# A change to a kernel

A Trainium2 kernel in Tile for eight cores. Each change is traced through the code before it is run; then its result is given, and at the end why.

## The inputs

From the reference program:

~~~python
kernel_name = 'mk_adj_resnorm_d2_adj_r2_ab6372'
~~~

The reference program's inputs, by name, type and shape, before any split over the cores:

~~~text
x: bfloat16 [16, 512, 256]
adj: bfloat16 [16, 512, 512]
nodemask: bfloat16 [16, 512]
L0_gnn_W1: bfloat16 [512, 256]
L0_gnn_b1: bfloat16 [512]
L0_gnn_gamma: bfloat16 [512]
L0_gnn_beta: bfloat16 [512]
L0_gnn_W2: bfloat16 [256, 512]
L0_gnn_b2: bfloat16 [256]
L1_gnn_Wqk: bfloat16 [256, 512]
L1_gnn_Wv: bfloat16 [256, 256]
~~~

## The kernel

This version passes the check below. Lines that stand in the diff are not repeated here, as marked.

~~~python
from concourse import bass, mybir
from concourse.libnrt import PhysicalAddress, logical_to_physical_core_id, get_dma_mask_from_physical
from concourse.masks import make_identity
BF = mybir.dt.bfloat16
F32 = mybir.dt.float32
OP = mybir.AluOpType
ACT = mybir.ActivationFunctionType
# ... lines 8 to 13 stand in the diff
        "x": (s8, None, None),
        "adj": (s8, None, None),
        "nodemask": (s8, None),
    }
def kernel(tc, ins, outs):
    nc = tc.nc
    x_d, adj_d, mask_d = ins["x"], ins["adj"], ins["nodemask"]
    W1_d, b1_d, gam_d, bet_d = ins["L0_gnn_W1"], ins["L0_gnn_b1"], ins["L0_gnn_gamma"], ins["L0_gnn_beta"]
    W2_d, b2_d = ins["L0_gnn_W2"], ins["L0_gnn_b2"]
    Wqk_d, Wv_d = ins["L1_gnn_Wqk"], ins["L1_gnn_Wv"]
# ... lines 24 to 34 stand in the diff
        make_identity(nc, ident[:])
        identf = cp.tile([128, 128], F32, name="identf")
        make_identity(nc, identf[:])
        onesb = cp.tile([128, 128], BF, name="onesb")
        nc.vector.memset(onesb[:], 1.0)
        onesf = cp.tile([128, 128], F32, name="onesf")
        nc.vector.memset(onesf[:], 1.0)
        epsc = cp.tile([128, 1], F32, name="epsc")
        nc.vector.memset(epsc[:], LN_EPS)
# ... lines 44 to 53 stand in the diff
        Wvn = cp.tile([128, 2, 256], BF, name="Wvn")
        b1c = cp.tile([128, 4], BF, name="b1c")
# ... lines 56 to 327 stand in the diff
                rank = arm.logical % 8
                base = arm.logical - rank
# ... lines 330 to 347 stand in the diff
                    if rank == 0:
                        tot = sum(bin(get_dma_mask_from_physical(ph[q], ph[0])).count("1") for q in range(1, 8))
                        if n == 0:
                            cc.wait_entry_barrier(synchronizes=[recv[0][:], recv[1][:]])
                        ov = out_d[:, :, :].rearrange("(r s) (p t) d -> s p r (t d)", s=2, t=4)[n]
                        nc.sync.dma_start(out=ov[:, 0, :], in_=outb[n][:].rearrange("p t d -> p (t d)"))
                        cc.wait_inc(cc.sems[n], tot, acquire=[recv[n][:]])
                        nc.sync.dma_start(out=ov[:, 1:8, :], in_=recv[n][:, 1:8, :])
                    else:
                        pa = PhysicalAddress.from_phys(ph[0], node_id=node)
                        cc.remote_dma(recv[n][:, rank, :], outb[n][:].rearrange("p t d -> p (t d)"), remote_sem=cc.sems[n],
                                      pid=pa.pnc, routing_id=pa.rid, dma_engine_mask=get_dma_mask_from_physical(arm.pa.phys, ph[0]))
                arms(body)
~~~

## The check

Each version is built for the chip and then run in the instruction-level simulator with its race detector on. The run must end, and the outputs must be finite and agree with the reference within bounds. A version can fail by a data race, a semaphore race, a deadlock, NaN or inf, wrong values, a read of memory that it has not written, or a refusal by the build. The simulator fills memory that was never written with NaN and refuses most reads of bytes that still belong to an earlier tile. Tile gives a tile its slot at its first write; tiles of one tag take their slots in the order in which the code first writes them, while other ready work may be reordered; a deadlock over slots is found when the kernel is built.

## Change 1, to the kernel above

~~~diff
--- before.py
+++ after.py
@@ -8,6 +8,83 @@
 AX = mybir.AxisListType
 LN_EPS = 1e-5
 NS = 2
+class _Plan:
+    BANKS = 8
+    XLAT = 0.2
+    def __init__(self):
+        self.ops = []
+    def add(self, name, variants, reads=(), writes=(), ps=(), hold=False, bias=0.0):
+        self.ops.append(dict(name=name, var=variants, reads=tuple(reads), writes=tuple(writes), ps=tuple(ps), hold=hold, bias=bias))
+    def order(self, free, avail):
+        ops = self.ops
+        writers, users = {}, {}
+        for i, o in enumerate(ops):
+            for k in o["writes"]:
+                writers.setdefault(k, []).append(i)
+            for v in o["ps"]:
+                users.setdefault(v, []).append(i)
+        deps, succ = [], [[] for _ in ops]
+        for i, o in enumerate(ops):
+            d = set()
+            for k in o["reads"]:
+                if k not in avail:
+                    d.update(j for j in writers[k] if j != i)
+            deps.append(d)
+            for j in d:
+                succ[j].append(i)
+        prio = [None] * len(ops)
+        def rank(i):
+            if prio[i] is None:
+                cost = min(c for c, _ in ops[i]["var"].values())
+                prio[i] = cost + max([rank(j) + self.XLAT for j in succ[i]], default=0.0)
+            return prio[i]
+        for i in range(len(ops)):
+            rank(i)
+        prio = [p + o["bias"] for p, o in zip(prio, ops)]
+        end, eng_of, bank_of = {}, {}, {}
+        bank_free = [0.0] * self.BANKS
+        left = {v: len(u) for v, u in users.items()}
+        todo = set(range(len(ops)))
+        out = []
+        while todo:
+            cand = []
+            for i in todo:
+                if any(j in todo for j in deps[i]):
+                    continue
+                o = ops[i]
+                bank_t = 0.0
+                need = [v for v in o["ps"] if v not in bank_of]
+                if need:
+                    idle = sorted(t for t in bank_free if t is not None)
+                    if len(idle) < len(need) + (2 if o["hold"] else 0):
+                        continue
+                    bank_t = idle[len(need) - 1] + self.XLAT
+                base = max([avail[k] for k in o["reads"] if k in avail], default=0.0)
+                best = None
+                for e, (c, fn) in o["var"].items():
+                    t = max(free[e], bank_t, base)
+                    for j in deps[i]:
+                        lat = 0.0 if (e == "PE" and eng_of[j] == "PE") else (0.13 if eng_of[j] == e else self.XLAT)
+                        t = max(t, end[j] + lat)
+                    if best is None or t + c < best[1]:
+                        best = (t, t + c, e, fn)
+                cand.append((best[0], -prio[i], i, best, need))
+            assert cand, "no instruction can start: PSUM banks are all held"
+            t0 = min(c[0] for c in cand)
+            st, _, i, best, need = min((c for c in cand if c[0] <= t0 + 0.1), key=lambda c: (c[1], c[0]))
+            for v in need:
+                b = min((x for x in range(self.BANKS) if bank_free[x] is not None), key=lambda x: bank_free[x])
+                bank_free[b] = None
+                bank_of[v] = b
+            end[i], eng_of[i] = best[1], best[2]
+            free[best[2]] = best[1]
+            todo.discard(i)
+            for v in ops[i]["ps"]:
+                left[v] -= 1
+                if left[v] == 0:
+                    bank_free[bank_of[v]] = max(end[j] for j in users[v])
+            out.append((best[0], ops[i], best[2], best[3], {v: bank_of[v] for v in need}))
+        return out
 def input_shard_spec():
     s8 = ("core_a", "core_b", "hbm")
     return {
@@ -24,11 +101,10 @@
     out_d = outs[0]
     with (
         tc.sbuf_pool(name="const", bufs=1) as cp,
-        tc.sbuf_pool(name="work", bufs=1) as wp,
-        tc.psum_pool(name="ps", bufs=6) as pp,
-        tc.psum_pool(name="psv", bufs=2) as pv,
+        tc.psum_pool(name="ps", bufs=1) as pp,
     ):
         nc.scalar.preload_act_table_set("natural_log_exp_and_others")
+        E = mybir.EngineType
         warm = cp.tile([128, 512], BF, name="warm")
         nc.vector.memset(warm[:], 0.0)
         ident = cp.tile([128, 128], BF, name="ident")
@@ -44,10 +120,11 @@
         adj_t, x_t, w_t, m_t, mB_t = [], [], [], [], []
         for n in range(NS):
             adj_t.append(cp.tile([128, 4, 512], BF, name=f"adj{n}"))
-            x_t.append(cp.tile([128, 4, 256], BF, name=f"x{n}"))
+            x_t.append(cp.tile([128, 4, 258], BF, name=f"x{n}"))
             w_t.append(cp.tile([128, 4], BF, name=f"w{n}"))
             m_t.append(cp.tile([128, 4], BF, name=f"m{n}"))
             mB_t.append(cp.tile([128, 512], BF, name=f"mB{n}"))
+            nc.vector.memset(x_t[n][:, :, 256:258], 1.0)
         W1n = cp.tile([128, 4, 256], BF, name="W1n")
         W2n = cp.tile([128, 2, 512], BF, name="W2n")
         Wqkn = cp.tile([128, 2, 512], BF, name="Wqkn")
@@ -56,272 +133,285 @@
         gamB = cp.tile([128, 512], BF, name="gamB")
         betB = cp.tile([128, 512], BF, name="betB")
         b2B = cp.tile([128, 256], BF, name="b2B")
+        avail = {}
+        lane = [9.75]
+        def load(eng, dst, src, key, us):
+            eng.dma_start(out=dst, in_=src)
+            lane[0] += us
+            avail[key] = lane[0] + 0.95
         def rows(ap):
             return ap.rearrange("(p t) d -> p t d", t=4)
-        def load_adj(n):
-            src = rows(adj_d[n])
-            nc.sync.dma_start(out=adj_t[n][:, 0:2, :], in_=src[:, 0:2, :])
-            nc.scalar.dma_start(out=adj_t[n][:, 2:4, :], in_=src[:, 2:4, :])
-        load_adj(0)
-        load_adj(1)
-        nc.gpsimd.dma_start(out=w_t[0][:], in_=adj_d[0, 0, :].rearrange("(p k) -> p k", k=4))
-        nc.gpsimd.dma_start(out=w_t[1][:], in_=adj_d[1, 0, :].rearrange("(p k) -> p k", k=4))
-        nc.gpsimd.dma_start(out=b1c[:], in_=b1_d[:].rearrange("(p t) -> p t", t=4))
-        nc.sync.dma_start(out=W1n[:], in_=rows(W1_d[:, :]))
-        nc.sync.dma_start(out=x_t[0][:], in_=rows(x_d[0]))
-        nc.sync.dma_start(out=x_t[1][:], in_=rows(x_d[1]))
-        nc.sync.dma_start(out=W2n[:], in_=W2_d[:, :].rearrange("(o p) h -> p o h", p=128))
-        nc.sync.dma_start(out=gamB[:], in_=gam_d[:].partition_broadcast(128))
-        nc.sync.dma_start(out=betB[:], in_=bet_d[:].partition_broadcast(128))
-        nc.sync.dma_start(out=b2B[:], in_=b2_d[:].partition_broadcast(128))
-        nc.sync.dma_start(out=Wqkn[:], in_=Wqk_d[:, :].rearrange("(o p) a -> p o a", p=128))
-        nc.sync.dma_start(out=Wvn[:], in_=Wv_d[:, :].rearrange("(o p) a -> p o a", p=128))
         for n in range(NS):
-            nc.sync.dma_start(out=mB_t[n][:], in_=mask_d[n].partition_broadcast(128))
-            nc.sync.dma_start(out=m_t[n][:], in_=mask_d[n].rearrange("(p t) -> p t", t=4))
+            for h in range(2):
+                load((nc.sync, nc.scalar)[h], adj_t[n][:, 2 * h:2 * h + 2, :], rows(adj_d[n])[:, 2 * h:2 * h + 2, :], f"adj{n}.{h}", 0.78)
+            load(nc.gpsimd, w_t[n][:], adj_d[n, 0, :].rearrange("(p k) -> p k", k=4), f"w{n}", 0.06)
+            load(nc.sync, x_t[n][:, :, 0:256], rows(x_d[n]), f"x{n}", 0.8)
+        load(nc.gpsimd, b1c[:], b1_d[:].rearrange("(p t) -> p t", t=4), "b1c", 0.06)
+        load(nc.sync, W1n[:], rows(W1_d[:, :]), "W1n", 0.8)
+        load(nc.sync, W2n[:], W2_d[:, :].rearrange("(o p) h -> p o h", p=128), "W2n", 0.8)
+        load(nc.sync, gamB[:], gam_d[:].partition_broadcast(128), "gamB", 0.4)
+        load(nc.sync, betB[:], bet_d[:].partition_broadcast(128), "betB", 0.4)
+        load(nc.sync, b2B[:], b2_d[:].partition_broadcast(128), "b2B", 0.2)
+        load(nc.sync, Wqkn[:], Wqk_d[:, :].rearrange("(o p) a -> p o a", p=128), "Wqkn", 0.8)
+        load(nc.sync, Wvn[:], Wv_d[:, :].rearrange("(o p) a -> p o a", p=128), "Wvn", 0.4)
+        for n in range(NS):
+            load(nc.sync, mB_t[n][:], mask_d[n].partition_broadcast(128), f"mB{n}", 0.4)
+            load(nc.sync, m_t[n][:], mask_d[n].rearrange("(p t) -> p t", t=4), f"m{n}", 0.06)
+        plan = _Plan()
+        PS, vt_kind = {}, {}
+        wtile = pp.tile([128, 512], F32, name="warmps", tag="b7")
+        V, S, G, PE = nc.vector, nc.scalar, nc.gpsimd, nc.tensor
+        def bank(name, dt=F32):
+            vt_kind[name] = ([128, 512] if dt == F32 else [128, 1024], dt)
+            return name
+        def tp(vt, pairs):
+            def f():
+                for col, src in pairs:
+                    PE.transpose(PS[vt][:, col:col + 128], src, ident[:])
+            return f
+        def mm(vt, items):
+            def f():
+                for col, w, terms in items:
+                    for i, (l, r) in enumerate(terms):
+                        PE.matmul(PS[vt][:, col:col + w], lhsT=l, rhs=r, start=(i == 0), stop=(i == len(terms) - 1))
+            return f
+        def pe_cost(items):
+            return sum(len(t) * max(0.027, w * 0.00047) for _, w, t in items)
+        def add_tp(name, vt, pairs, reads, writes=(), bias=0.0):
+            plan.add(name, {"PE": (len(pairs) * 0.06, tp(vt, pairs))}, reads, (vt,) + tuple(writes), (vt,), bias=bias)
+        def add_mm(name, vt, items, reads, hold=False, bias=0.0):
+            plan.add(name, {"PE": (pe_cost(items), mm(vt, items))}, reads, (vt + ":" + name,), (vt,), hold=hold, bias=bias)
+        def add(name, variants, reads, writes, ps=(), bias=0.0):
+            plan.add(name, variants, reads, writes, ps, bias=bias)
         W1T = cp.tile([128, 2, 512], BF, name="W1T")
         W2cT = cp.tile([128, 4, 256], BF, name="W2cT")
         Mm = cp.tile([128, 2, 256], BF, name="Mm")
         tB = cp.tile([128, 256], F32, name="tB")
         b1f = cp.tile([128, 4], F32, name="b1f")
-        def pst():
-            return pp.tile([128, 1024], BF, name="tr", tag="mm")
-        def psf():
-            return pp.tile([128, 512], F32, name="mm", tag="mm")
-        def transposes(dst_ps, pairs):
-            for col, src in pairs:
-                nc.tensor.transpose(dst_ps[:, col:col + 128], src, ident[:])
-        def prep_w1():
-            ps = pst()
-            transposes(ps, [(kd * 512 + t * 128, W1n[:, t, kd * 128:(kd + 1) * 128]) for kd in range(2) for t in range(4)])
-            nc.vector.tensor_copy(W1T[:].rearrange("p a b -> p (a b)"), ps[:])
-            nc.vector.tensor_copy(b1f[:], b1c[:])
         W2g = cp.tile([128, 2, 512], F32, name="W2g")
         W2c = cp.tile([128, 2, 512], BF, name="W2c")
         junk = cp.tile([128, 512], BF, name="junk")
         w2s = cp.tile([128, 8], F32, name="w2sm")
-        def prep_w2a():
-            for o in range(2):
-                nc.vector.scalar_tensor_tensor(W2g[:, o, :], W2n[:, o, :], 1.0, gamB[:], OP.mult, OP.mult, accum_out=w2s[:, o:o + 1])
-                nc.vector.scalar_tensor_tensor(junk[:], W2n[:, o, :], 1.0, betB[:], OP.mult, OP.mult, accum_out=w2s[:, 2 + o:3 + o])
-            nc.vector.tensor_scalar_mul(w2s[:, 4:6], w2s[:, 0:2], 1.0 / 512)
-            for o in range(2):
-                nc.vector.tensor_scalar(W2c[:, o, :], W2g[:, o, :], w2s[:, 4 + o:5 + o], None, OP.subtract)
-        def prep_w2b():
-            ps = pst()
-            W2cv = W2c[:].rearrange("p o (q t) -> p o t q", t=4)
-            transposes(ps, [(t * 256 + o * 128, W2cv[:, o, t, :]) for t in range(4) for o in range(2)])
-            nc.scalar.copy(W2cT[:].rearrange("p a b -> p (a b)"), ps[:])
-            dg = cp.tile([128, 2, 128], F32, name="tdg")
-            tps = psf()
-            for o in range(2):
-                nc.gpsimd.tensor_scalar(dg[:, o, :], identf[:], w2s[:, 2 + o:3 + o], 1.0, OP.mult, OP.mult)
-                nc.tensor.matmul(tps[:, o * 128:(o + 1) * 128], lhsT=onesf[:], rhs=dg[:, o, :], start=True, stop=True)
-            nc.scalar.copy(tB[:], tps[:, 0:256])
+        dg = cp.tile([128, 2, 128], F32, name="tdg")
         WT = cp.tile([128, 4, 256], BF, name="WT")
-        def prep_ma():
-            ps = pst()
-            transposes(ps, [(ab * 256 + o * 128, Wqkn[:, o, ab * 128:(ab + 1) * 128]) for ab in range(4) for o in range(2)])
-            nc.scalar.copy(WT[:].rearrange("p a b -> p (a b)"), ps[:])
-        def prep_mb():
-            mp = psf()
-            for o in range(2):
-                for a in range(2):
-                    nc.tensor.matmul(mp[:, o * 256:(o + 1) * 256], lhsT=WT[:, a, o * 128:(o + 1) * 128], rhs=WT[:, 2 + a, :], start=(a == 0), stop=(a == 1))
-            nc.scalar.copy(Mm[:].rearrange("p a b -> p (a b)"), mp[:])
+        vt = bank("pW1", BF)
+        add_tp("trW1", vt, [(kd * 512 + t * 128, W1n[:, t, kd * 128:(kd + 1) * 128]) for kd in range(2) for t in range(4)], ["W1n"])
+        add("W1T", {"DVE": (0.6, lambda: V.tensor_copy(W1T[:].rearrange("p a b -> p (a b)"), PS["pW1"][:])),
+                    "ACT": (0.9, lambda: S.copy(W1T[:].rearrange("p a b -> p (a b)"), PS["pW1"][:]))}, [vt], ["W1T"], [vt])
+        add("b1f", {"DVE": (0.07, lambda: V.tensor_copy(b1f[:], b1c[:]))}, ["b1c"], ["b1f"])
+        for o in range(2):
+            add(f"W2g{o}", {"DVE": (0.6, lambda o=o: V.scalar_tensor_tensor(W2g[:, o, :], W2n[:, o, :], 1.0, gamB[:], OP.mult, OP.mult, accum_out=w2s[:, o:o + 1]))},
+                ["W2n", "gamB"], [f"W2g{o}"])
+            add(f"W2b{o}", {"DVE": (0.6, lambda o=o: V.scalar_tensor_tensor(junk[:], W2n[:, o, :], 1.0, betB[:], OP.mult, OP.mult, accum_out=w2s[:, 2 + o:3 + o]))},
+                ["W2n", "betB"], [f"W2b{o}"])
+            add(f"W2m{o}", {"DVE": (0.07, lambda o=o: V.tensor_scalar_mul(w2s[:, 4 + o:5 + o], w2s[:, o:o + 1], 1.0 / 512))}, [f"W2g{o}"], [f"W2m{o}"])
+            add(f"W2c{o}", {"DVE": (0.4, lambda o=o: V.tensor_scalar(W2c[:, o, :], W2g[:, o, :], w2s[:, 4 + o:5 + o], None, OP.subtract))}, [f"W2m{o}"], [f"W2c{o}"])
+            add(f"dg{o}", {"POOL": (0.34, lambda o=o: G.tensor_scalar(dg[:, o, :], identf[:], w2s[:, 2 + o:3 + o], 1.0, OP.mult, OP.mult))}, [f"W2b{o}"], [f"dg{o}"])
+        W2cv = W2c[:].rearrange("p o (q t) -> p o t q", t=4)
+        vt = bank("pW2", BF)
+        add_tp("trW2", vt, [(t * 256 + o * 128, W2cv[:, o, t, :]) for t in range(4) for o in range(2)], ["W2c0", "W2c1"])
+        add("W2cT", {"ACT": (0.9, lambda: S.copy(W2cT[:].rearrange("p a b -> p (a b)"), PS["pW2"][:])),
+                     "DVE": (0.6, lambda: V.tensor_copy(W2cT[:].rearrange("p a b -> p (a b)"), PS["pW2"][:]))}, [vt], ["W2cT"], [vt])
+        vt = bank("pT")
+        add_mm("tB", vt, [(o * 128, 128, [(onesf[:], dg[:, o, :])] * 1) for o in range(2)], ["dg0", "dg1"])
+        add("tBe", {"ACT": (0.26, lambda: S.copy(tB[:], PS["pT"][:, 0:256]))}, ["pT:tB"], ["tB"], [vt])
+        vt = bank("pWq", BF)
+        add_tp("trWq", vt, [(ab * 256 + o * 128, Wqkn[:, o, ab * 128:(ab + 1) * 128]) for ab in range(4) for o in range(2)], ["Wqkn"])
+        add("WT", {"ACT": (0.9, lambda: S.copy(WT[:].rearrange("p a b -> p (a b)"), PS["pWq"][:])),
+                   "DVE": (0.6, lambda: V.tensor_copy(WT[:].rearrange("p a b -> p (a b)"), PS["pWq"][:]))}, [vt], ["WT"], [vt])
+        vt = bank("pM")
+        add_mm("Mm", vt, [(o * 256, 256, [(WT[:, a, o * 128:(o + 1) * 128], WT[:, 2 + a, :]) for a in range(2)]) for o in range(2)], ["WT"])
+        add("Mme", {"ACT": (0.48, lambda: S.copy(Mm[:].rearrange("p a b -> p (a b)"), PS["pM"][:]))}, ["pM:Mm"], ["Mm"], [vt])
+        outb = [cp.tile([128, 4, 256], BF, name=f"ob{n}") for n in range(NS)]
         def rstd_of(dst, var):
-            nc.scalar.activation(dst, var, ACT.Ln, bias=epsc[:])
-            nc.scalar.activation(dst, dst, ACT.Exp, scale=-0.5)
-        outb = []
-        for n in range(NS):
-            outb.append(cp.tile([128, 4, 256], BF, name=f"ob{n}"))
-        def norm_tile(dst, src, mv, rs, nb, t):
-            if t % 2 == 0:
-                nc.vector.tensor_scalar(dst, src, mv[:, t, 0:1], rs[:, t:t + 1], OP.subtract, OP.mult)
-            else:
-                nc.scalar.activation(dst, src, ACT.Identity, scale=rs[:, t:t + 1], bias=nb[:, t:t + 1])
-        def sample(n):
+            def on_act():
+                S.activation(dst, var, ACT.Ln, bias=epsc[:])
+                S.activation(dst, dst, ACT.Exp, scale=-0.5)
+            return {"POOL": (0.15, lambda: G.tensor_scalar(dst, var, LN_EPS, -0.5, OP.add, OP.pow)), "ACT": (0.45, on_act)}
+        def sample(n, bias):
             adj, x, w, m, mB = adj_t[n], x_t[n], w_t[n], m_t[n], mB_t[n]
             def T(shape, dt, name):
-                return wp.tile(shape, dt, name=f"{name}_{n}")
+                return cp.tile(shape, dt, name=f"{name}_{n}")
+            def k_(s):
+                return f"{s}_{n}"
+            def add_(name, variants, reads, writes, ps=()):
+                add(k_(name), variants, reads, writes, ps, bias=bias)
+            def mm_(name, vt, items, reads, hold=False):
+                add_mm(name, vt, items, reads, hold, bias)
+                return vt + ":" + name
+            def tr_(name, vt, pairs, reads):
+                plan.add(name, {"PE": (len(pairs) * 0.06, tp(vt, pairs))}, reads, (vt + ":" + name,), (vt,), bias=bias)
+                return vt + ":" + name
             H = T([128, 4, 512], BF, "H")
-            for t in (0, 2):
-                nc.vector.tensor_scalar(H[:, t:t + 2, :], adj[:, t:t + 2, :], 0.0, None, OP.not_equal)
             HT = T([128, 4, 512], BF, "HT")
-            HTB = T([128, 4, 512], BF, "HTB")
-            Be = T([128, 4], F32, "Be")
-            Ber = T([128, 4], F32, "Ber")
+            for h in range(2):
+                sl = slice(2 * h, 2 * h + 2)
+                add_(f"H{h}", {"DVE": (0.335, lambda sl=sl: V.tensor_scalar(H[:, sl, :], adj[:, sl, :], 0.0, None, OP.not_equal))}, [f"adj{n}.{h}"], [k_(f"H{h}")])
+            Hk = [k_("H0"), k_("H1")]
             Hv = H[:].rearrange("p t (q k) -> p t k q", k=4)
             for kk in range(2):
-                ps = pst()
-                transposes(ps, [(k2 * 512 + t * 128, Hv[:, t, kk * 2 + k2, :]) for k2 in range(2) for t in range(4)])
-                k = kk * 2
-                nc.scalar.activation(HT[:, k, :], ps[:, 0:512], ACT.Copy, accum_out=Be[:, k:k + 1])
-                nc.vector.tensor_scalar(HT[:, k + 1, :], ps[:, 512:1024], 1.0, 0.0, OP.mult, OP.add, accum_out=Be[:, k + 1:k + 2])
-            nc.vector.tensor_scalar_max(Ber[:], Be[:], 1.0)
-            nc.vector.reciprocal(Ber[:], Ber[:])
-            for k in range(4):
-                nc.vector.tensor_scalar_mul(HTB[:, k, :], HT[:, k, :], Ber[:, k:k + 1])
-            yield
-            dps = psf()
-            for t in range(4):
-                for k in range(4):
-                    nc.tensor.matmul(dps[:, t:t + 1], lhsT=HT[:, k, t * 128:(t + 1) * 128], rhs=w[:, k:k + 1], start=(k == 0), stop=(k == 3))
+                vt = bank(k_(f"pH{kk}"), BF)
+                key = tr_(f"trH{kk}", vt, [(k2 * 512 + t * 128, Hv[:, t, kk * 2 + k2, :]) for k2 in range(2) for t in range(4)], Hk)
+                dst = HT[:, 2 * kk:2 * kk + 2, :].rearrange("p a b -> p (a b)")
+                add_(f"HT{kk}", {"DVE": (0.6, lambda vt=vt, dst=dst: V.tensor_copy(dst, PS[vt][:])),
+                                 "ACT": (0.9, lambda vt=vt, dst=dst: S.copy(dst, PS[vt][:]))}, [key], [k_(f"HT{kk}")], [vt])
+            HTk = [k_("HT0"), k_("HT1")]
+            Ber = T([128, 4], F32, "Ber")
+            ma = T([128, 4, 256], BF, "ma")
+            for j in range(4):
+                vt = bank(k_(f"pm{j}"))
+                key = mm_(f"m{j}", vt, [(0, 257, [(Hv[:, c, j, :], x[:, c, 0:257]) for c in range(4)])], Hk + [f"x{n}"])
+                add_(f"Bem{j}", {"DVE": (0.07, lambda vt=vt, j=j: V.tensor_scalar_max(Ber[:, j:j + 1], PS[vt][:, 256:257], 1.0))}, [key], [k_(f"Bem{j}")], [vt])
+                add_(f"Ber{j}", {"DVE": (0.07, lambda j=j: V.reciprocal(Ber[:, j:j + 1], Ber[:, j:j + 1]))}, [k_(f"Bem{j}")], [k_(f"Ber{j}")])
+                add_(f"ma{j}", {"ACT": (0.37, lambda vt=vt, j=j: S.activation(ma[:, j, :], PS[vt][:, 0:256], ACT.Copy, scale=Ber[:, j:j + 1])),
+                                "DVE": (0.33, lambda vt=vt, j=j: V.tensor_scalar_mul(ma[:, j, :], PS[vt][:, 0:256], Ber[:, j:j + 1]))}, [key, k_(f"Ber{j}")], [k_(f"ma{j}")], [vt])
             D = T([128, 4], F32, "D")
-            Dm = T([128, 4], F32, "Dm")
-            nc.vector.tensor_scalar(Dm[:], dps[:, 0:4], 0.0, None, OP.is_gt)
-            nc.vector.tensor_scalar_max(D[:], dps[:, 0:4], 1e-30)
-            nc.vector.reciprocal(D[:], D[:])
-            nc.vector.tensor_tensor(D[:], D[:], Dm[:], OP.mult)
+            Dr = T([128, 4], F32, "Dr")
             Dg = T([128, 4, 128], BF, "Dg")
-            for t in range(4):
-                nc.gpsimd.tensor_scalar(Dg[:, t, :], ident[:], D[:, t:t + 1], 1.0, OP.mult, OP.mult)
-            A = T([128, 4, 512], BF, "A")
-            for i in range(4):
-                aps = psf()
-                for k in range(4):
-                    nc.tensor.matmul(aps[:, 0:512 - 128 * i], lhsT=HTB[:, k, i * 128:(i + 1) * 128], rhs=HT[:, k, i * 128:512], start=(k == 0), stop=(k == 3))
-                nc.scalar.copy(A[:, i, i * 128:512], aps[:, 0:512 - 128 * i])
-            yield
-            dbp = psf()
-            for t in range(4):
-                nc.tensor.matmul(dbp[:, t * 128:(t + 1) * 128], lhsT=onesb[:], rhs=Dg[:, t, :], start=True, stop=True)
-            ps = pst()
-            off = [0, 0, 128, 384]
-            for i in range(1, 4):
-                transposes(ps, [(off[i] + j * 128, A[:, j, i * 128:(i + 1) * 128]) for j in range(i)])
-                nc.vector.tensor_copy(A[:, i, 0:i * 128], ps[:, off[i]:off[i] + i * 128])
             DB = T([128, 512], F32, "DB")
-            nc.scalar.copy(DB[:], dbp[:])
-            adjm = T([128, 4, 512], BF, "adjm")
-            yield
+            vt = bank(k_("pD"))
+            key = mm_("D", vt, [(t, 1, [(HT[:, k, t * 128:(t + 1) * 128], w[:, k:k + 1]) for k in range(4)]) for t in range(4)], HTk + [f"w{n}"])
+            add_("Dx", {"DVE": (0.07, lambda vt=vt: V.tensor_scalar_max(Dr[:], PS[vt][:, 0:4], 1e-30))}, [key], [k_("Dx")], [vt])
+            add_("Dr", {"DVE": (0.07, lambda: V.reciprocal(Dr[:], Dr[:]))}, [k_("Dx")], [k_("Dr")])
+            add_("D", {"DVE": (0.07, lambda vt=vt: V.scalar_tensor_tensor(D[:], PS[vt][:, 0:4], 0.0, Dr[:], OP.is_gt, OP.mult))}, [key, k_("Dr")], [k_("D")], [vt])
+            def dgf(eng):
+                def f():
+                    for t in range(4):
+                        eng.tensor_scalar(Dg[:, t, :], ident[:], D[:, t:t + 1], 1.0, OP.mult, OP.mult)
+                return f
+            add_("Dg", {"DVE": (0.45, dgf(V)), "POOL": (1.36, dgf(G))}, [k_("D")], [k_("Dg")])
+            vt = bank(k_("pDB"))
+            key = mm_("DB", vt, [(t * 128, 128, [(onesb[:], Dg[:, t, :])]) for t in range(4)], [k_("Dg")])
+            add_("DBe", {"ACT": (0.48, lambda vt=vt: S.copy(DB[:], PS[vt][:])), "DVE": (0.6, lambda vt=vt: V.tensor_copy(DB[:], PS[vt][:]))}, [key], [k_("DB")], [vt])
             zT = T([128, 2, 512], BF, "zT")
             for o in range(2):
-                zps = psf()
-                for c in range(4):
-                    nc.tensor.matmul(zps[:], lhsT=x[:, c, o * 128:(o + 1) * 128], rhs=A[:, c, :], start=(c == 0), stop=(c == 3))
-                nc.vector.tensor_tensor(zT[:, o, :], zps[:], DB[:], OP.mult)
+                vt = bank(k_(f"pz{o}"))
+                key = mm_(f"z{o}", vt, [(0, 512, [(ma[:, k, o * 128:(o + 1) * 128], HT[:, k, :]) for k in range(4)])], HTk + [k_(f"ma{j}") for j in range(4)])
+                add_(f"zT{o}", {"DVE": (0.6, lambda vt=vt, o=o: V.tensor_tensor(zT[:, o, :], PS[vt][:], DB[:], OP.mult))}, [key, k_("DB")], [k_(f"zT{o}")], [vt])
             x2b = T([128, 4, 256], BF, "x2b")
-            nc.gpsimd.tensor_tensor(x2b[:], x[:], x[:], OP.add)
-            nc.gpsimd.tensor_tensor(x2b[:], x2b[:], b2B[:].unsqueeze(1).to_broadcast([128, 4, 256]), OP.add)
+            adjm = T([128, 4, 512], BF, "adjm")
+            for h in range(4):
+                add_(f"x2{h}", {"POOL": (0.52, lambda h=h: G.tensor_tensor(x2b[:, h, :], x[:, h, 0:256], x[:, h, 0:256], OP.add))}, [f"x{n}"], [k_(f"x2{h}")])
+                add_(f"x2b{h}", {"POOL": (0.52, lambda h=h: G.tensor_tensor(x2b[:, h, :], x2b[:, h, :], b2B[:], OP.add))}, [k_(f"x2{h}"), "b2B"], [k_(f"x2b{h}")])
             for t in range(4):
-                nc.gpsimd.tensor_tensor(adjm[:, t, :], adj[:, t, :], mB[:], OP.mult)
-            yield
+                add_(f"adjm{t}", {"POOL": (1.1, lambda t=t: G.tensor_tensor(adjm[:, t, :], adj[:, t, :], mB[:], OP.mult))}, [f"adj{n}.{t // 2}", f"mB{n}"], [k_(f"adjm{t}")])
             hT = T([128, 4, 512], BF, "hT")
             hq = T([128, 4, 512], BF, "hq")
             for t in range(4):
-                hps = psf()
-                for o in range(2):
-                    nc.tensor.matmul(hps[:], lhsT=W1T[:, o, t * 128:(t + 1) * 128], rhs=zT[:, o, :], start=(o == 0), stop=(o == 1))
-                nc.scalar.activation(hT[:, t, :], hps[:], ACT.Relu, bias=b1f[:, t:t + 1])
-                nc.vector.tensor_tensor(hq[:, t, :], hT[:, t, :], hT[:, t, :], OP.mult)
-            yield
-            wps = []
-            for ct in range(4):
-                wps.append(psf())
+                vt = bank(k_(f"ph{t}"))
+                key = mm_(f"h{t}", vt, [(0, 512, [(W1T[:, o, t * 128:(t + 1) * 128], zT[:, o, :]) for o in range(2)])], ["W1T", k_("zT0"), k_("zT1")])
+                add_(f"hT{t}", {"ACT": (0.57, lambda vt=vt, t=t: S.activation(hT[:, t, :], PS[vt][:], ACT.Relu, bias=b1f[:, t:t + 1])),
+                                "DVE": (0.6, lambda vt=vt, t=t: V.tensor_scalar(hT[:, t, :], PS[vt][:], b1f[:, t:t + 1], 0.0, OP.add, OP.max))}, [key, "b1f"], [k_(f"hT{t}")], [vt])
+                add_(f"hq{t}", {"DVE": (0.335, lambda t=t: V.tensor_tensor(hq[:, t, :], hT[:, t, :], hT[:, t, :], OP.mult)),
+                                "ACT": (0.5, lambda t=t: S.activation(hq[:, t, :], hT[:, t, :], ACT.Square)),
+                                "POOL": (1.1, lambda t=t: G.tensor_tensor(hq[:, t, :], hT[:, t, :], hT[:, t, :], OP.mult))}, [k_(f"hT{t}")], [k_(f"hq{t}")])
+            hTk = [k_(f"hT{t}") for t in range(4)]
+            st = T([128, 8], F32, "st")
+            rs = T([128, 4], F32, "rs")
+            vt = bank(k_("ps"))
+            key = mm_("hs", vt, [(c2, 1, [(hT[:, t, c2 * 128:(c2 + 1) * 128], onesb[:, 0:1]) for t in range(4)]) for c2 in range(4)]
+                      + [(4 + c2, 1, [(hq[:, t, c2 * 128:(c2 + 1) * 128], onesb[:, 0:1]) for t in range(4)]) for c2 in range(4)], hTk + [k_(f"hq{t}") for t in range(4)])
+            add_("st", {"DVE": (0.07, lambda vt=vt: V.tensor_scalar_mul(st[:], PS[vt][:, 0:8], 1.0 / 512))}, [key], [k_("st")], [vt])
+            add_("mu2", {"DVE": (0.07, lambda: V.tensor_tensor(rs[:], st[:, 0:4], st[:, 0:4], OP.mult))}, [k_("st")], [k_("mu2")])
+            add_("va", {"DVE": (0.07, lambda: V.tensor_tensor(rs[:], st[:, 4:8], rs[:], OP.subtract))}, [k_("mu2")], [k_("va")])
+            add_("vb", {"DVE": (0.07, lambda: V.tensor_scalar_max(rs[:], rs[:], 0.0))}, [k_("va")], [k_("vb")])
+            add_("rs", rstd_of(rs[:], rs[:]), [k_("vb")], [k_("rs")])
+            xw = T([128, 4, 256], BF, "xw")
+            for h in range(2):
+                vt = bank(k_(f"px{h}"))
+                key = mm_(f"x{h}", vt, [(c2 * 256, 256, [(hT[:, t, (2 * h + c2) * 128:(2 * h + c2 + 1) * 128], W2cT[:, t, :]) for t in range(4)]) for c2 in range(2)], hTk + ["W2cT"], hold=True)
+                for c2 in range(2):
+                    ct = 2 * h + c2
+                    add_(f"xw{ct}", {"DVE": (0.396, lambda vt=vt, ct=ct, c2=c2: V.scalar_tensor_tensor(xw[:, ct, :], PS[vt][:, c2 * 256:(c2 + 1) * 256], rs[:, ct:ct + 1], tB[:], OP.mult, OP.add))},
+                         [key, k_("rs"), "tB"], [k_(f"xw{ct}")], [vt])
+            mb = T([128, 4, 256], BF, "mb")
+            for h in range(2):
+                vt = bank(k_(f"pn{h}"))
+                key = mm_(f"n{h}", vt, [(j2 * 256, 256, [(Hv[:, c, 2 * h + j2, :], xw[:, c, :]) for c in range(4)]) for j2 in range(2)], Hk + [k_(f"xw{c}") for c in range(4)])
+                for j2 in range(2):
+                    j = 2 * h + j2
+                    add_(f"mb{j}", {"ACT": (0.37, lambda vt=vt, j=j, j2=j2: S.activation(mb[:, j, :], PS[vt][:, j2 * 256:(j2 + 1) * 256], ACT.Copy, scale=Ber[:, j:j + 1])),
+                                    "DVE": (0.33, lambda vt=vt, j=j, j2=j2: V.tensor_scalar_mul(mb[:, j, :], PS[vt][:, j2 * 256:(j2 + 1) * 256], Ber[:, j:j + 1]))},
+                         [key, k_(f"Ber{j}")], [k_(f"mb{j}")], [vt])
+            r = T([128, 4, 256], F32, "r")
+            x1 = T([128, 4, 256], BF, "x1")
+            def layernorm(tag, r, dst):
+                bst = T([128, 4, 6], F32, "bst" + tag)
+                mv = T([128, 4, 2], F32, "mv" + tag)
+                rs_ = T([128, 4], F32, "rs" + tag)
+                nb = T([128, 4], F32, "nb" + tag)
                 for t in range(4):
-                    nc.tensor.matmul(wps[ct][:, 0:256], lhsT=hT[:, t, ct * 128:(ct + 1) * 128], rhs=W2cT[:, t, :], start=(t == 0), stop=(t == 3))
-                if ct == 1:
-                    sps = psf()
-                    for c2 in range(4):
-                        for t in range(4):
-                            nc.tensor.matmul(sps[:, c2:c2 + 1], lhsT=hT[:, t, c2 * 128:(c2 + 1) * 128], rhs=onesb[:, 0:1], start=(t == 0), stop=(t == 3))
-                        for t in range(4):
-                            nc.tensor.matmul(sps[:, 4 + c2:5 + c2], lhsT=hq[:, t, c2 * 128:(c2 + 1) * 128], rhs=onesb[:, 0:1], start=(t == 0), stop=(t == 3))
-            st = T([128, 8], F32, "st")
-            nc.vector.tensor_scalar_mul(st[:], sps[:, 0:8], 1.0 / 512)
-            var = T([128, 4], F32, "var")
-            nc.vector.tensor_tensor(var[:], st[:, 0:4], st[:, 0:4], OP.mult)
-            nc.vector.tensor_tensor(var[:], st[:, 4:8], var[:], OP.subtract)
-            nc.vector.tensor_scalar_max(var[:], var[:], 0.0)
-            rs = T([128, 4], F32, "rs")
-            rstd_of(rs[:], var[:])
-            xw = T([128, 4, 256], BF, "xw")
-            for ct in range(4):
-                nc.vector.scalar_tensor_tensor(xw[:, ct, :], wps[ct][:, 0:256], rs[:, ct:ct + 1], tB[:], OP.mult, OP.add)
-            yield
-            r = T([128, 4, 256], F32, "r")
-            bst = T([128, 4, 6], F32, "bst")
-            mv = T([128, 4, 2], F32, "mv")
-            rs1 = T([128, 4], F32, "rs1")
-            nb1 = T([128, 4], F32, "nb1")
-            x1 = T([128, 4, 256], BF, "x1")
-            for ct in range(4):
-                yps = psf()
-                for c in range(4):
-                    nc.tensor.matmul(yps[:, 0:256], lhsT=A[:, c, ct * 128:(ct + 1) * 128], rhs=xw[:, c, :], start=(c == 0), stop=(c == 3))
-                nc.vector.scalar_tensor_tensor(r[:, ct, :], yps[:, 0:256], D[:, ct:ct + 1], x2b[:, ct, :], OP.mult, OP.add)
-                nc.vector.bn_stats(bst[:, ct, :], r[:, ct, :])
-                nc.vector.bn_aggr(mv[:, ct, :], bst[:, ct, :])
-                if ct % 2 == 1:
-                    sl = slice(ct - 1, ct + 1)
-                    rstd_of(rs1[:, sl], mv[:, sl, 1])
-                    nc.vector.scalar_tensor_tensor(nb1[:, sl], mv[:, sl, 0], -1.0, rs1[:, sl], OP.mult, OP.mult)
-                    for t in (ct - 1, ct):
-                        norm_tile(x1[:, t, :], r[:, t, :], mv, rs1, nb1, t)
-            yield
+                    add_(f"bn{tag}{t}", {"DVE": (0.335, lambda t=t: V.bn_stats(bst[:, t, :], r[:, t, :]))}, [k_(f"{tag}{t}")], [k_(f"bst{tag}{t}")])
+                    add_(f"ag{tag}{t}", {"DVE": (0.075, lambda t=t: V.bn_aggr(mv[:, t, :], bst[:, t, :]))}, [k_(f"bst{tag}{t}")], [k_(f"mv{tag}{t}")])
+                for h in range(2):
+                    sl = slice(2 * h, 2 * h + 2)
+                    add_(f"rs{tag}{h}", rstd_of(rs_[:, sl], mv[:, sl, 1]),
+                         [k_(f"mv{tag}{2 * h}"), k_(f"mv{tag}{2 * h + 1}")], [k_(f"rs{tag}{h}")])
+                    add_(f"nb{tag}{h}", {"DVE": (0.07, lambda sl=sl: V.scalar_tensor_tensor(nb[:, sl], mv[:, sl, 0], -1.0, rs_[:, sl], OP.mult, OP.mult))},
+                         [k_(f"rs{tag}{h}")], [k_(f"nb{tag}{h}")])
+                    t = 2 * h
+                    add_(f"no{tag}{t}", {"DVE": (0.323, lambda t=t: V.tensor_scalar(dst[:, t, :], r[:, t, :], mv[:, t, 0:1], rs_[:, t:t + 1], OP.subtract, OP.mult))},
+                         [k_(f"rs{tag}{h}")], [k_(f"out{tag}{t}")])
+                    t = 2 * h + 1
+                    add_(f"no{tag}{t}", {"ACT": (0.49, lambda t=t: S.activation(dst[:, t, :], r[:, t, :], ACT.Identity, scale=rs_[:, t:t + 1], bias=nb[:, t:t + 1]))},
+                         [k_(f"nb{tag}{h}")], [k_(f"out{tag}{t}")])
+            for h in range(2):
+                vt = bank(k_(f"py{h}"))
+                for c2 in range(2):
+                    ct = 2 * h + c2
+                    key = mm_(f"y{ct}", vt, [(c2 * 256, 256, [(HT[:, k, ct * 128:(ct + 1) * 128], mb[:, k, :]) for k in range(4)])], HTk + [k_(f"mb{k}") for k in range(4)])
+                    add_(f"r{ct}", {"DVE": (0.396, lambda vt=vt, ct=ct, c2=c2: V.scalar_tensor_tensor(r[:, ct, :], PS[vt][:, c2 * 256:(c2 + 1) * 256], D[:, ct:ct + 1], x2b[:, ct, :], OP.mult, OP.add))},
+                         [key, k_("D"), k_(f"x2b{ct}")], [k_(f"A{ct}")], [vt])
+            layernorm("A", r, x1)
             x1T = T([128, 2, 512], BF, "x1T")
-            ps = pst()
-            transposes(ps, [(o * 512 + t * 128, x1[:, t, o * 128:(o + 1) * 128]) for t in range(4) for o in range(2)])
-            nc.scalar.copy(x1T[:, 0, :], ps[:, 0:512])
-            nc.vector.tensor_copy(x1T[:, 1, :], ps[:, 512:1024])
-            yield
             y2T = T([128, 2, 512], BF, "y2T")
+            for h in range(2):
+                vt = bank(k_(f"pu{h}"), BF)
+                keys = [tr_(f"u{t}", vt, [(o * 256 + (t % 2) * 128, x1[:, t, o * 128:(o + 1) * 128]) for o in range(2)], [k_(f"outA{t}")]) for t in (2 * h, 2 * h + 1)]
+                dst = x1T[:, :, h * 256:(h + 1) * 256]
+                add_(f"x1T{h}", {"DVE": (0.33, lambda vt=vt, dst=dst: V.tensor_copy(dst, PS[vt][:, 0:512].rearrange("p (a b) -> p a b", a=2))),
+                                 "ACT": (0.48, lambda vt=vt, dst=dst: S.copy(dst, PS[vt][:, 0:512].rearrange("p (a b) -> p a b", a=2)))}, keys, [k_(f"x1T{h}")], [vt])
+            x1Tk = [k_("x1T0"), k_("x1T1")]
             for o in range(2):
-                yps = psf()
-                for q in range(2):
-                    nc.tensor.matmul(yps[:], lhsT=Mm[:, q, o * 128:(o + 1) * 128], rhs=x1T[:, q, :], start=(q == 0), stop=(q == 1))
-                nc.scalar.copy(y2T[:, o, :], yps[:])
-            yield
+                vt = bank(k_(f"pq{o}"))
+                key = mm_(f"q{o}", vt, [(0, 512, [(Mm[:, q, o * 128:(o + 1) * 128], x1T[:, q, :]) for q in range(2)])], ["Mm"] + x1Tk)
+                add_(f"y2T{o}", {"ACT": (0.48, lambda vt=vt, o=o: S.copy(y2T[:, o, :], PS[vt][:])),
+                                 "DVE": (0.6, lambda vt=vt, o=o: V.tensor_copy(y2T[:, o, :], PS[vt][:]))}, [key], [k_(f"y2T{o}")], [vt])
             wv = T([128, 4], F32, "wv")
             junk2 = T([128, 512], BF, "junk2")
             for t in range(4):
-                sp = psf()
-                for o in range(2):
-                    nc.tensor.matmul(sp[:], lhsT=y2T[:, o, t * 128:(t + 1) * 128], rhs=x1T[:, o, :], start=(o == 0), stop=(o == 1))
-                nc.vector.scalar_tensor_tensor(
-                    junk2[:].rearrange("p (a b) -> p a b", a=4), sp[:].rearrange("p (a b) -> p a b", a=4), 1.0 / 16.0,
-                    adjm[:, t, :].rearrange("p (q k) -> p k q", k=4), OP.mult, OP.mult, accum_out=wv[:, t:t + 1])
-            nc.vector.tensor_tensor(wv[:], wv[:], m[:], OP.mult)
-            yield
-            v = []
-            for h in range(2):
-                vp = pv.tile([128, 512], F32, name="v", tag="v")
-                for t2 in range(2):
-                    t = h * 2 + t2
-                    for o in range(2):
-                        nc.tensor.matmul(vp[:, t2 * 256:(t2 + 1) * 256], lhsT=x1T[:, o, t * 128:(t + 1) * 128], rhs=Wvn[:, o, :], start=(o == 0), stop=(o == 1))
-                v.append(vp)
-            sm = T([128, 16], F32, "sm")
-            nc.vector.reduce_max(sm[:, 0:1], wv[:], AX.X)
-            mps = psf()
-            nc.tensor.transpose(mps[0:1, 0:128], sm[:, 0:1], identf[:])
-            nc.vector.reduce_max(sm[0:1, 1:2], mps[0:1, 0:128], AX.X)
-            mps2 = psf()
-            nc.tensor.matmul(mps2[:, 0:1], lhsT=onesf[0:1, :], rhs=sm[0:1, 1:2], start=True, stop=True)
-            nc.vector.tensor_scalar_mul(sm[:, 2:3], mps2[:, 0:1], -1.0)
+                vt = bank(k_(f"pS{t}"))
+                key = mm_(f"S{t}", vt, [(0, 512, [(y2T[:, o, t * 128:(t + 1) * 128], x1T[:, o, :]) for o in range(2)])], x1Tk + [k_("y2T0"), k_("y2T1")])
+                add_(f"wv{t}", {"DVE": (0.6, lambda vt=vt, t=t: V.scalar_tensor_tensor(
+                    junk2[:].rearrange("p (a b) -> p a b", a=4), PS[vt][:].rearrange("p (a b) -> p a b", a=4), 1.0 / 16.0,
+                    adjm[:, t, :].rearrange("p (q k) -> p k q", k=4), OP.mult, OP.mult, accum_out=wv[:, t:t + 1]))}, [key, k_(f"adjm{t}")], [k_(f"wv{t}")], [vt])
+            vts = []
+            for h in range(2):
+                vt = bank(k_(f"pv{h}"))
+                vts.append((vt, mm_(f"v{h}", vt, [(t2 * 256, 256, [(x1T[:, o, (2 * h + t2) * 128:(2 * h + t2 + 1) * 128], Wvn[:, o, :]) for o in range(2)]) for t2 in range(2)], x1Tk + ["Wvn"], hold=True)))
+            sm = T([128, 8], F32, "sm")
             e = T([128, 4], F32, "e")
-            nc.scalar.activation(e[:], wv[:], ACT.Exp, bias=sm[:, 2:3], accum_out=sm[:, 3:4])
-            mps3 = psf()
-            nc.tensor.matmul(mps3[:, 0:1], lhsT=onesf[:], rhs=sm[:, 3:4], start=True, stop=True)
-            nc.vector.reciprocal(sm[:, 4:5], mps3[:, 0:1])
-            nc.vector.tensor_scalar_mul(e[:], e[:], sm[:, 4:5])
+            add_("wm", {"DVE": (0.07, lambda: V.tensor_tensor(wv[:], wv[:], m[:], OP.mult))}, [k_(f"wv{t}") for t in range(4)] + [f"m{n}"], [k_("wm")])
+            add_("mx", {"DVE": (0.07, lambda: V.reduce_max(sm[:, 0:1], wv[:], AX.X))}, [k_("wm")], [k_("mx")])
+            vt = bank(k_("pa"))
+            plan.add(k_("mxT"), {"PE": (0.1, lambda vt=vt: PE.transpose(PS[vt][0:1, 0:128], sm[:, 0:1], identf[:]))}, [k_("mx")], [k_("mxT")], [vt], bias=bias)
+            add_("mx2", {"DVE": (0.15, lambda vt=vt: V.reduce_max(sm[0:1, 1:2], PS[vt][0:1, 0:128], AX.X))}, [k_("mxT")], [k_("mx2")], [vt])
+            vt = bank(k_("pb"))
+            plan.add(k_("mxB"), {"PE": (0.1, lambda vt=vt: PE.matmul(PS[vt][:, 0:1], lhsT=onesf[0:1, :], rhs=sm[0:1, 1:2], start=True, stop=True))}, [k_("mx2")], [k_("mxB")], [vt], bias=bias)
+            add_("nmx", {"DVE": (0.07, lambda vt=vt: V.tensor_scalar_mul(sm[:, 2:3], PS[vt][:, 0:1], -1.0))}, [k_("mxB")], [k_("nmx")], [vt])
+            add_("ex", {"ACT": (0.28, lambda: S.activation(e[:], wv[:], ACT.Exp, bias=sm[:, 2:3], accum_out=sm[:, 3:4]))}, [k_("nmx")], [k_("ex")])
+            vt = bank(k_("pc"))
+            plan.add(k_("sum"), {"PE": (0.1, lambda vt=vt: PE.matmul(PS[vt][:, 0:1], lhsT=onesf[:], rhs=sm[:, 3:4], start=True, stop=True))}, [k_("ex")], [k_("sum")], [vt], bias=bias)
+            add_("pr", {"DVE": (0.07, lambda vt=vt: V.tensor_scalar(e[:], e[:], PS[vt][:, 0:1], None, OP.divide))}, [k_("sum")], [k_("pr")], [vt])
             r2 = T([128, 4, 256], F32, "r2")
-            bst2 = T([128, 4, 6], F32, "bst2")
-            mv2 = T([128, 4, 2], F32, "mv2")
-            rs2 = T([128, 4], F32, "rs2")
-            nb2 = T([128, 4], F32, "nb2")
             for t in range(4):
-                nc.vector.scalar_tensor_tensor(r2[:, t, :], v[t // 2][:, (t % 2) * 256:(t % 2 + 1) * 256], e[:, t:t + 1], x1[:, t, :], OP.mult, OP.add)
-                nc.vector.bn_stats(bst2[:, t, :], r2[:, t, :])
-                nc.vector.bn_aggr(mv2[:, t, :], bst2[:, t, :])
-                if t % 2 == 1:
-                    sl = slice(t - 1, t + 1)
-                    rstd_of(rs2[:, sl], mv2[:, sl, 1])
-                    nc.vector.scalar_tensor_tensor(nb2[:, sl], mv2[:, sl, 0], -1.0, rs2[:, sl], OP.mult, OP.mult)
-                    for q in (t - 1, t):
-                        norm_tile(outb[n][:, q, :], r2[:, q, :], mv2, rs2, nb2, q)
-            yield
+                vt, key = vts[t // 2]
+                add_(f"r2{t}", {"DVE": (0.396, lambda vt=vt, t=t: V.scalar_tensor_tensor(r2[:, t, :], PS[vt][:, (t % 2) * 256:(t % 2 + 1) * 256], e[:, t:t + 1], x1[:, t, :], OP.mult, OP.add))},
+                     [key, k_("pr"), k_(f"outA{t}")], [k_(f"B{t}")], [vt])
+            layernorm("B", r2, outb[n])
+        sample(0, 6.0)
+        sample(1, 0.0)
+        free0 = {"PE": 11.0, "DVE": 9.5, "ACT": 9.5, "POOL": 12.3}
         recv = [cp.tile([128, 8, 1024], BF, name=f"recv{n}") for n in range(NS)]
         def arms(fn):
             for arm in tc.SwitchCoreId([mybir.EngineType.Pool, mybir.EngineType.SP]):
@@ -330,18 +420,14 @@
                 node = arm.node_id_4
                 ph = [logical_to_physical_core_id(base + q, node, trn_type="TRN2") for q in range(8)]
                 fn(arm, rank, ph, node)
-        E = mybir.EngineType
-        wps_ = psf()
-        for i in range(9):
-            nc.tensor.matmul(wps_[:], lhsT=warm[:, 0:128], rhs=warm[:], start=True, stop=True)
-        prep = {(1, 0): [prep_w1], (0, 2): [prep_w2a], (1, 2): [prep_w2b], (1, 3): [prep_ma], (1, 4): [prep_mb]}
         with tc.manual_schedule(engines={E.PE, E.Activation, E.DVE, E.Pool}):
-            gens = [sample(0), sample(1)]
-            for step in range(12):
-                for n in range(NS):
-                    next(gens[n], None)
-                    for f in prep.get((n, step), []):
-                        f()
+            for i in range(9):
+                nc.tensor.matmul(wtile[:], lhsT=warm[:, 0:128], rhs=warm[:], start=True, stop=True)
+            for st_, o, eng, fn, new in plan.order(free0, avail):
+                for vt, b in new.items():
+                    shape, dt = vt_kind[vt]
+                    PS[vt] = pp.tile(shape, dt, name=f"{vt}", tag=f"b{b}")
+                fn()
         with tc.collective(replica_groups=[list(range(8))], shared_outs=[r[:] for r in recv], sems=NS) as cc:
             for n in range(NS):
                 def body(arm, rank, ph, node, n=n):
~~~

### Trace

1. The diff in order.
- `_Plan` is added: a build-time list scheduler that picks an order, an engine and one of 8 PSUM banks per op.
- Pools: `work`, `ps` (6) and `psv` (2) give way to `const` plus one PSUM pool with `bufs=1` and tags `b0`..`b7`.
- `x_t` grows to `[128, 4, 258]`, with ones in columns 256:258.
- Loads are reordered through `load`, which fills `avail`.
- Weight preparation becomes plan ops.
- `sample` becomes plan ops: A and HTB go, replaced by `ma`, `mb` and direct products with H and HT. Some ops gain engine variants, with `pow` on GpSimd and `divide` on VectorE among the new operators.
- The warm-up matmuls move inside `manual_schedule`, and the plan is emitted there.

2. PSUM space. Tiles are `[128, 512]` F32 or `[128, 1024]` BF, both 2048 bytes, one bank. Eight tags with one slot make 8 banks, 16 KiB, which is all of PSUM. The old pools were 6 + 2, also 8. It fits exactly.

3. Can a new tile of a tag be emitted before the old tile's last user? A bank is set to None on assignment and returned only where `left[v] == 0`, after every op listing `v` has been placed. Each op is appended to `out` when placed, so all old accesses precede the new first write. First placements: a free bank of time 0.0, lowest index first, so b0, b1 and so on. `wtile` takes b7 before the plan, and its nine matmuls come first in program order. Its release depends only on them. No slot cycle arises.

4. Can the `assert cand` fire? Ops that keep a bank while needing another bank are `x{h}`, `v{h}` and `z{o}`.
- `hold=True` demands `len(need) + 2` idle banks, three here, and so leaves two.
- `z{o}` is not marked, and its evacuation needs DB, hence `pD` and `pDB`. Two samples hold at most 4 such banks.
- `px` of a sample needs that sample's zT, so its `pz` banks are already back. `pv` comes after its `px`.
- At most two long-held banks per sample exist at once, 4 of 8. Other banks drain through ops needing no further bank, such as `ma`, `mb`, `wv` and `y2T`.

A candidate always remains.

5. Do all dependency keys resolve? `writers[k]` would raise a KeyError for an unknown name.
- `"pT:tB"` and `"pM:Mm"` match `vt + ":" + name` in `add_mm`.
- `r{ct}` writes `k_(f"A{ct}")`, and `layernorm("A", ...)` reads `k_(f"{tag}{t}")`, the same string; B likewise.
- `outA{t}` feeds `u{t}` and `r2{t}`.
- `adj{n}.{h}`, `w{n}`, `x{n}`, `m{n}`, `mB{n}` and the weight names are in `avail`. `x0` the load and `px0_0:x0` the product differ.

6. The planner takes only read-after-write edges. Does any in-place write break this? Chains on one buffer are linked: Bem, Ber; Dx, Dr; mu2, va, vb, rs; x2, x2b; wv, wm; ex, pr. `ex` reads `wv` after mx, mx2 and nmx, all after wm. `W2c{o}` reads `W2g` through `W2m{o}`. `junk` and `junk2` are never read. Emission therefore always puts the writer before its reader, and Tile adds the semaphores.

7. Late binding in lambdas. Loop variables are bound as defaults: `o=o`, `sl=sl`, `vt=vt, j=j, j2=j2`. `mm` and `tp` capture arguments. `layernorm` locals belong to each call. The lambdas without defaults, such as `mu2`, use `st` and `rs`, bound once per sample. `W1T` names `PS["pW1"]` literally. Nothing binds late.

8. The algebra.
- `Hv[:, c, j, :]` has node row p*4+c on partitions and edge q*4+j as columns. Its product with `x[:, c, 0:257]` over c = 0..3 gives H^T x in 256 columns and the edge degree in column 256.
- The ones in column 256 come from the memset; the DMA writes 0:256. Column 257 is never read.
- `ma` is scaled by 1/max(Be, 1). `z{o}` sums ma[k]^T HT[k] over k, which equals x^T A of the old code.
- The second pass is `mb`, then `y{ct}` with HT columns ct*128..+128, node p*4+ct, matching `D[:, ct]` and `x2b[:, ct]`.
- D remains (d > 0) times 1/max(d, 1e-30). `rs` is (var + eps)^-0.5 either way.

Values should differ only by bf16 rounding.

9. Accumulation groups. `pn0` holds columns 0:256 with c = 0..3, then 256:512. The second group's first matmul clears the bank's bits, yet the first group is complete, and the Trainium skill (PSUM) says only bits are cleared, not data. `hs` runs 8 groups one after another. `py0` takes `y0` and `y1` as whole groups, each a single op. No group is left open.

10. Bank collision? `y1` may write `py0` while `r0` reads it on VectorE; `mb0` on ScalarE and `mb1` on VectorE may read the same `pn0` bank. The planner ignores this. These accesses are in one Tile tensor, and Tile serializes a same-bank pair of two engines even at disjoint columns. The scalar `PS[vt][:, 0:1]` in `pr` belongs to the same tracked tile. Closed by that serialization.

11. Operand legality. GpSimd ops touch only SBUF: `dg`, `Dg`, x2b, adjm, hq, and `rstd_of` on rs and mv. `D` has one tensor from PSUM (`PS[vt][:, 0:4]`) and `Dr` in SBUF. `pr` has a PSUM pointer scalar; the Trainium skill (PSUM) states that pointer scalars do not count towards the one-PSUM-input limit. `ma` on ScalarE uses a `[128, 1]` scale. Matmul widths are at most 512. Whether GpSimd accepts `pow`, VectorE `divide`, or `ACT.Copy` a pointer scale, the Trainium skill does not say in full; no printed line refuses them.

12. Transposes into `pu{h}`: columns o*256 + (t%2)*128, so 0, 256 for even t and 128, 384 for odd. The copy reads 0:512 as `(a b)`, into `x1T[:, :, h*256:(h+1)*256]`. All read bytes are written, since `keys` lists both u ops.

13. SBUF. Samples take about 49 KiB each, recv 32 KiB, weights and inputs under 50 KiB. The sum is near 180 KiB against about 208 KiB. Removed A and HTB offset the added `ma` and `mb`. Tile names carry the `_n` suffix or are unique, so no two tiles share a slot in `cp`.

14. Weighing. The riskiest new access is a shared PSUM bank under the planner's reuse, closed by `left[v] == 0` and Tile's same-bank ordering. What remains is an operator refused by the builder, notably `pow` on GpSimd, with no line supporting that. The forecast is a pass.

Verdict before the run: it passes the check (chance of passing: 77 in 100).

### Result

The version was refused by the build.

~~~text
AssertionError: tensor_scalar on nc.gpsimd: op0=add and op1=pow must each be one of bypass, add, subtract, mult, max, min, is_equal, is_gt, is_ge, is_le, is_lt, the Pool engine's TENSOR_SCALAR op set (neuron-cc: NCC_IXCG966 "Instruction engine check failed (Pool)"; a bit-vector op pair is a Vector-engine-only form there, NCC_IBIR766). not_equal and the bit-vector ops run on nc.vector.tensor_scalar; divide, pow, mod and abs_max on neither engine's tensor_scalar
~~~

## Trying a fix

Step 11 left open whether GpSimd takes `pow` and VectorE `divide`; the message answers both. It refuses `op1=pow` of the pair `op0=add and op1=pow` in the `POOL` variant of `rstd_of`, `G.tensor_scalar(...)`, and puts `divide` and `pow` on neither engine's `tensor_scalar`, so `pr` falls too. `rstd_of` needs its ScalarE variant alone; `pr` needs `reciprocal` and a multiply.

~~~diff
--- before.py
+++ after.py
@@ -228,5 +228,5 @@
                 S.activation(dst, var, ACT.Ln, bias=epsc[:])
                 S.activation(dst, dst, ACT.Exp, scale=-0.5)
-            return {"POOL": (0.15, lambda: G.tensor_scalar(dst, var, LN_EPS, -0.5, OP.add, OP.pow)), "ACT": (0.45, on_act)}
+            return {"ACT": (0.45, on_act)}
         def sample(n, bias):
             adj, x, w, m, mB = adj_t[n], x_t[n], w_t[n], m_t[n], mB_t[n]
@@ -403,5 +403,8 @@
             vt = bank(k_("pc"))
             plan.add(k_("sum"), {"PE": (0.1, lambda vt=vt: PE.matmul(PS[vt][:, 0:1], lhsT=onesf[:], rhs=sm[:, 3:4], start=True, stop=True))}, [k_("ex")], [k_("sum")], [vt], bias=bias)
-            add_("pr", {"DVE": (0.07, lambda vt=vt: V.tensor_scalar(e[:], e[:], PS[vt][:, 0:1], None, OP.divide))}, [k_("sum")], [k_("pr")], [vt])
+            def normalize(vt=vt):
+                V.reciprocal(sm[:, 4:5], PS[vt][:, 0:1])
+                V.tensor_scalar_mul(e[:], e[:], sm[:, 4:5])
+            add_("pr", {"DVE": (0.14, normalize)}, [k_("sum")], [k_("pr")], [vt])
             r2 = T([128, 4, 256], F32, "r2")
             for t in range(4):
~~~

Both refused forms go. `Ln` then `Exp` with `epsc`, and `reciprocal` then a multiply, stood in the passing kernel. Column 4 of `sm` lies inside its 8 columns and is otherwise unused, so no space is added. `rs` work moves to ScalarE, which alters the planned order and bank reuse, but bank release still follows the last user. A further refusal, such as a pointer scale with `ACT.Copy`, or a fault in simulation may still be hidden. A pass is likelier than not. Chance of passing: 80 in 100.

The patched version passed the check.

The pass confirms that the check takes both replacements together and that the plan still completes and gives right values; neither hunk was tested alone, and the patched version was not run on a chip. The patch cures the fault for the check. It gives up the GpSimd choice for the `rs` ops and the single-instruction divide in `pr`, whose PSUM bank the planner now counts as held across the multiply too.

## Why change 1 failed

The rule comes from the build: Pool's `tensor_scalar` takes only the operators of its list, and each of the two must be on it; `add` is there, `pow` is not. The second rule, which no run tested alone, puts `divide` on neither engine's `tensor_scalar`, and `pr` had no other variant. Before the change, Ln with Exp, and `reciprocal` with a multiply, kept both operators out.

On a chip. The build refuses this version, so no program exists and nothing reaches a chip.

The trace in hindsight. Step 11 went wrong. It left open whether `pow` on GpSimd and `divide` on VectorE are accepted, then closed with "no printed line refuses them", which treats the absence of a rule as permission. Step 14 repeated this, yet named the very operator that failed. The printed code gave a warning: the kernel before the change uses `ACT.Ln` and `ACT.Exp` for the norm and `reciprocal` followed by a multiply for the softmax, and its printed `tensor_scalar` calls use neither operator. The planner's cost of 0.15, against 0.45 on ScalarE, made the GpSimd variant probable. Step 11's pointer-scalar rule for PSUM is true, but it says nothing of the operator.

Step 4 holds on one point that matters here: `pD` stays held until the op `D` while `pz` banks wait, but `Dx`, `Dr` and `D` need no further bank, so it drains; the patched version keeps those lines.

To carry over. When a change gives `tensor_scalar` an operator that the earlier code did not use on that engine, treat it as unproven until a rule admits it: per the message, `pow` and `divide` run on neither GpSimd's nor VectorE's form.
